# A change to a kernel

A Trainium2 kernel in Tile for eight cores. Each change is traced through the code before it is run; then its result is given, and at the end why.

## The inputs

From the reference program:

~~~python
kernel_name = 'mk_seq_preln_d2_jaxref_r8_c53f82'
~~~

The reference program's inputs, by name, type and shape, before any split over the cores:

~~~text
L0_attn_x: bfloat16 [2, 1024, 256]
L0_attn_Wq: bfloat16 [256, 256]
L0_attn_Wk: bfloat16 [256, 256]
L0_attn_Wv: bfloat16 [256, 256]
L0_attn_Wo: bfloat16 [256, 256]
L0_ffn_weight: bfloat16 [256, 256]
L0_ffn_gamma: bfloat16 [256]
L0_ffn_beta: bfloat16 [256]
L0_ffn_ln_weight: bfloat16 [256]
L0_ffn_ln_bias: bfloat16 [256]
L1_attn_W_Q: bfloat16 [16, 256, 128]
L1_attn_W_K: bfloat16 [16, 256, 128]
L1_attn_W_V: bfloat16 [16, 256, 128]
L1_attn_W_O: bfloat16 [16, 128, 256]
L1_attn_b_Q: bfloat16 [16, 128]
L1_attn_b_K: bfloat16 [16, 128]
L1_attn_b_V: bfloat16 [16, 128]
L1_attn_b_O: bfloat16 [256]
L1_ffn_gate_weight: bfloat16 [64, 256]
L1_ffn_Wg: bfloat16 [64, 176, 256]
L1_ffn_Wu: bfloat16 [64, 176, 256]
L1_ffn_Wd: bfloat16 [64, 256, 176]
L1_ffn_Sg: bfloat16 [352, 256]
L1_ffn_Su: bfloat16 [352, 256]
L1_ffn_Sd: bfloat16 [256, 352]
~~~

## The kernel

This version passes the check below. Parts that the changes do not touch are left out, as marked.

~~~python
import math
from contextlib import ExitStack
import numpy as np
import ml_dtypes
import concourse.bass as bass
from concourse import mybir
from concourse.kernels.custom_comms.mesh import (
    tile_mesh_allgather_device,
    tile_mesh_alltoall_device,
)
F32, F16, BF16 = mybir.dt.float32, mybir.dt.float16, mybir.dt.bfloat16
Act = mybir.ActivationFunctionType
Alu = mybir.AluOpType
X = mybir.AxisListType.X
from concourse.libnrt import PhysicalAddress, get_dma_mask_from_physical, logical_to_physical_core_id
from concourse.kernels.custom_comms.operand import DstId, remote_transfer
GROUPS = [list(range(8))]
def _engines(me, targets):
    reach = [get_dma_mask_from_physical(me, t) & 0xFFFF for t in targets]
    if len(targets) == 1:
        return reach
    per = 16 // len(targets)
# ... lines 23 to 30 left out
class P2P:
    def __init__(self, tc, shared, nsem=1, stream=None):
        self.tc, self.nsem, self.shared = tc, nsem, list(shared)
        self.cm = tc.collective(replica_groups=GROUPS, shared_outs=self.shared, sems=nsem + 1, stream=stream)
    def __enter__(self):
        self.cc = self.cm.__enter__()
        self.passed = self.cc.remote_sem_update_broadcast(self.cc.sems[self.nsem]).ins
        self.first = True
        return self
    def __exit__(self, *a):
        return self.cm.__exit__(*a)
    def send(self, plan, local=None):
        tc, cc = self.tc, self.cc
        for arm in tc.SwitchCoreId([mybir.EngineType.Pool], n=256):
            rank = arm.logical % 8
            base = arm.logical - rank
            par = arm.node_id_4 & 1
            todo = plan(rank)
            phys = [logical_to_physical_core_id(base + x[0], par, trn_type="TRN2") for x in todo]
            if not todo:
                tc.nc.gpsimd.memset(self.idle, 0.0)
                continue
            masks = _engines(arm.pa.phys % 128, phys)
            tr = []
            for (r, src, dst, sem), ph, m in zip(todo, phys, masks):
                pa = PhysicalAddress.from_phys(ph)
                tr.append(remote_transfer(dst_ids=[DstId(rid=pa.rid, pnc=pa.pnc)], dma_engine_mask=m, remote_sem=cc.sems[sem].sem, src=src, dst=dst))
            cc.remote_dma_fused(tr, local_sem=None if local is None else cc.sems[local])
    def sent(self, sem, n, bufs):
        self.cc.wait_inc(self.cc.sems[sem], n, acquire_for_writing=bufs, block_collective=True)
    def wait(self, sem, n, bufs, ns=None):
        self.cc.wait_inc(self.cc.sems[sem], n, acquire=bufs, expected_ns=ns)
        if self.first:
            self.cc.wait_inc(self.cc.sems[self.nsem], self.passed.remote_sem_inc(), acquire=bufs)
            self.first = False
EPS = 1e-5
DBG = None
# ... lines 68 to 92 left out
    same = ee[:, None] == ee[None, :]
# ... lines 94 to 110 left out
def kernel(tc, ins, outs):
    nc = tc.nc
    V, S, T, G, DMA = nc.vector, nc.scalar, nc.tensor, nc.gpsimd, nc.sync
# ... lines 114 to 117 left out
    cp = tc.tile_pool(name="consts", bufs=1)
    sp = tc.tile_pool(name="sb", bufs=1)
    with cp as cpool, sp as sb, ExitStack() as stack, ExitStack() as stack2:
        PS = {}
        def phase(**tags):
            stack.close()
            PS.clear()
            PS.update(tags)
            PS["pool"] = stack.enter_context(tc.tile_pool(name="ps" + "_".join(tags), bufs=1, space=bass.MemoryType.PSUM, reuse_waits="tile"))
        def pt_(tag, shape, dt, name):
            return PS["pool"].tile(shape, dt, name=name, tag=tag, bufs=PS[tag])
# ... lines 129 to 134 left out
        def st(shape, dt, name, **kw):
            return sb.tile(shape, dt, name=name, tag=share.get(name, name), **kw)
        def wk(shape, dt, name):
            return sb.tile(shape, dt, name=name, tag="wk", bufs=8)
        def big(shape, dt, name):
            return pt_("big", shape, dt, name)
        def one(shape, dt, name):
            return pt_("one", shape, dt, name)
        def acc(shape, dt, name):
            return pt_("acc", shape, dt, name)
        def wps(shape, dt, name):
            return pt_("wps", shape, dt, name)
        def dbg(name, ap):
            if DBG is not None and name in DBG:
                nc.sync.dma_start(out=DBG[name](nc, ap), in_=ap)
        S.preload_act_table_set("natural_log_exp_and_others")
        C = {}
        dts = {"id16": F16, "iota": F16, "sel": F32, "id32": F32, "rope": F32, "rows": F16, "slot": F32}
        data = _consts()
        def load_const(k, q=None):
            a = data[k]
            d = nc.inline_tensor(a, name="c_" + k)
            t = cpool.tile([128, a.shape[1]], dts.get(k, BF16), name="k_" + k, tag="k_" + k)
            (q or DMA).dma_start(out=t[:], in_=d[:, :])
            C[k] = t
# ... lines 160 to 177 left out
        wf_sb = st([128, 2, 256], BF16, "wf_sb")
        DMA.dma_start(out=wf_sb[:], in_=ins["L0_ffn_weight"].rearrange("(t p) d -> p t d", p=128))
        gb = st([128, 3, 256], BF16, "gb")
        for i, n in enumerate(("L0_ffn_ln_weight", "L0_ffn_ln_bias", "L1_attn_b_O")):
            DMA.dma_start(out=gb[:, i, :], in_=ins[n][:].rearrange("(o d) -> o d", o=1).broadcast_to([128, 256]))
        gbo = st([128, 2, 2], BF16, "gbo")
# ... lines 184 to 216 left out
        onesbf = cpool.tile([128, 128], BF16, name="onesbf", tag="onesbf")
        V.memset(onesbf[:], 1.0)
        ones1 = cpool.tile([1, 128], F32, name="ones1", tag="ones1")
        V.memset(ones1[:], 1.0)
        lnsc = cpool.tile([128, 1], F32, name="lnsc", tag="lnsc")
        V.memset(lnsc[:], math.log(0.0625))
        epst = cpool.tile([128, 2], F32, name="epst", tag="epst")
        V.memset(epst[:, 0:1], EPS)
        V.memset(epst[:, 1:2], EPS * EPS)
        def layernorm(src, dst, nt, nm, double=False):
            st6 = st([128, nt, 6], F32, nm + "_s6")
            mv = st([128, nt, 2], F32, nm + "_mv")
# ... lines 229 to 241 left out
        phase(sa=3, zt=1, ms=1)
        rope = C["rope"][:].rearrange("p (t c d) -> p t c d", t=8, c=2)
        QK = st([128, 8, 2, 4, 32], F16, "QK")
        va = st([128, 8, 4, 32], F16, "va")
# ... lines 246 to 262 left out
        QT = st([128, 1024], F16, "QT")
        KT = st([128, 1024], F16, "KT")
        for g in range(2):
# ... lines 266 to 270 left out
            S.copy(out=xT[:, 0, 512 * g : 512 * g + 512], in_=px[:, 0])
            (V.tensor_copy if g == 0 else S.copy)(out=xT[:, 1, 512 * g : 512 * g + 512], in_=px[:, 1])
            if g == 0:
                wT = st([128, 2, 192], F16, "wT")
                pw = pt_("sa", [128, 2, 192], F16, "pw")
                for i in range(3):
                    for k in range(2):
# ... lines 278 to 281 left out
            for t in range(4 * g, 4 * g + 4):
                V.bn_aggr(out=mv0[:, t, :], in_=st0[:, t, :])
            S.activation(out=lv0[:, tt], in_=mv0[:, tt, 1], func=Act.Ln, bias=epst[:, 0:1])
            S.activation(out=rs0[:, tt], in_=lv0[:, tt], func=Act.Exp, scale=-0.5)
            V.tensor_tensor(out=ropeS[:, tt], in0=rope[:, tt], in1=rs0[:, tt].unsqueeze(2).unsqueeze(3).broadcast_to([128, 4, 2, 16]), op=Alu.mult)
            pq = pt_("sa", [128, 4, 256], F32, "pq")
            for t in range(4):
                for k in range(2):
                    T.matmul(pq[:, t, 0:192], xT[:, k, 128 * (4 * g + t) : 128 * (4 * g + t) + 128], wT[:, k, :], start=(k == 0), stop=(k == 1))
            t1 = sb.tile([128, 4, 128], F16, name="rt1", tag="rt1", bufs=1)
            t2 = sb.tile([128, 4, 128], F16, name="rt2", tag="rt2", bufs=1)
            V.tensor_tensor(
                out=t1[:].rearrange("p t (h d) -> p t h d", d=16),
                in0=pq[:, :, 0:128].rearrange("p t (h d) -> p t h d", d=16),
                in1=ropeS[:, tt, 0, :].unsqueeze(2).broadcast_to([128, 4, 8, 16]),
                op=Alu.mult,
            )
            pv2 = pq[:, :, 0:128].rearrange("p t (h j c) -> p t h j c", j=8, c=2)
            t2v = t2[:].rearrange("p t (h j c) -> p t h j c", j=8, c=2)
            sv = ropeS[:, tt, 1, :].rearrange("p t (j c) -> p t j c", c=2)
            for c in range(2):
                V.tensor_tensor(out=t2v[:, :, :, :, c], in0=pv2[:, :, :, :, 1 - c], in1=sv[:, :, :, c].unsqueeze(2).broadcast_to([128, 4, 8, 8]), op=Alu.mult)
            V.tensor_tensor(
                out=QK[:, tt, :, :, 0:16].rearrange("p t c h d -> p (t c h) d"),
                in0=t1[:].rearrange("p t (h d) -> p (t h) d", d=16),
                in1=t2[:].rearrange("p t (h d) -> p (t h) d", d=16),
                op=Alu.add,
            )
            V.tensor_tensor(
                out=va[:, tt, :, 0:16],
                in0=pq[:, :, 128:192].rearrange("p t (h d) -> p t h d", d=16),
                in1=rs0[:, tt].unsqueeze(2).unsqueeze(3).broadcast_to([128, 4, 4, 16]),
                op=Alu.mult,
            )
            for c, d in ((0, QT), (1, KT)):
                p = pt_("ms", [128, 512], F16, "pqk")
                for t in range(4):
                    T.transpose(p[:, 128 * t : 128 * t + 128], QK[:, 4 * g + t, c].rearrange("p h d -> p (h d)"), C["id16"][:])
                S.copy(out=d[:, 512 * g : 512 * g + 512], in_=p[:])
        sq = st([128, 64, 16], F16, "sq")
        qk16 = QK[:].rearrange("p t c h d -> p (t c h) d")[:, :, 0:16]
        V.tensor_tensor(out=sq[:], in0=qk16, in1=qk16, op=Alu.mult)
        n2 = st([128, 8, 2, 4], F32, "n2")
        V.tensor_reduce(out=n2[:].rearrange("p t c h -> p (t c h)"), in_=sq[:], axis=X, op=Alu.add)
        n2m = st([128, 8], F32, "n2m")
        V.tensor_reduce(out=n2m[:], in_=n2[:].rearrange("p t c h -> p (c h) t"), axis=X, op=Alu.max)
        pnb = pt_("ms", [4, 2, 128], F32, "pnb")
        for c in range(2):
            T.transpose(pnb[:, c, :], n2m[:, 4 * c : 4 * c + 4], C["id32"][:])
        nb = st([4, 2], F32, "nb")
        V.tensor_reduce(out=nb[:], in_=pnb[:], axis=X, op=Alu.max)
        nbp = st([4, 1], F32, "nbp")
        V.tensor_tensor(out=nbp[:], in0=nb[:, 0:1], in1=nb[:, 1:2], op=Alu.mult)
        pnb = pt_("ms", [1, 4], F32, "pnb1")
        T.transpose(pnb[:], nbp[:], C["id32"][:4, :4])
        nb1 = st([1, 1], F32, "nb1")
        V.tensor_reduce(out=nb1[:], in_=pnb[:], axis=X, op=Alu.max)
        flag = st([1, 1], mybir.dt.int32, "flag")
        V.tensor_scalar(out=flag[:], in0=nb1[:], scalar1=1600.0, scalar2=None, op0=Alu.is_gt)
        sendA = st([128, 4, 256], F16, "sendA")
        aS = st([128, 4, 256], F16, "aS")
        xA = stack2.enter_context(P2P(tc, [aS[:]]))
        def attention(Q, pdt, safe):
            pend = []
            def values(b, kp, pp, zt):
                for c in range(2):
                    k = 2 * kp + c
                    o = 128 * c if kp == b else 0
                    for j in range(4):
                        T.matmul(zt[32 * j : 32 * j + 32, o:256], va[:, k, j, :], pp[j // 2][:, j % 2, 256 * c : 256 * c + 256 - o], start=(k == 0), stop=(k == 2 * b + 1), tile_position=(0, 32 * j))
            def finish(b, zt):
                zs = sb.tile([128, 256], F32, name="zs", tag="zs", bufs=2)
                V.tensor_copy(out=zs[:], in_=zt[:])
                bc = pt_("ms", [128, 256], F32, "bc")
                T.matmul(bc[:], C["sel"][:], zs[:], start=True, stop=True)
                lr = sb.tile([128, 256], F32, name="lr", tag="lr", bufs=1)
                S.activation(out=lr[:], in_=bc[:], func=Act.Ln, scale=0.0625)
                rr = sb.tile([128, 256], F32, name="rr", tag="rr", bufs=1)
                S.activation(out=rr[:], in_=lr[:], func=Act.Exp, scale=-1.0, bias=lnsc[:, 0:1])
                V.tensor_tensor(out=sendA[:, b, :], in0=zs[:], in1=rr[:], op=Alu.mult)
            def flush(n):
                while len(pend) > n:
                    f, a = pend.pop(0)
                    f(*a)
            for b in range(4):
                q0 = 256 * b
                zt = pt_("zt", [128, 256], F32, "zt")
                for kp in range(b + 1):
                    diag = kp == b
                    pp = []
                    for jp in range(2):
                        s = pt_("sa", [128, 2, 512], F32, "s0t")
                        if diag and safe:
                            for jj in range(2):
                                T.matmul(s[:, jj, 0:384], C["idbf"][:], C["maskT"][:], start=True, stop=False)
                        for c in range(2):
                            k = 2 * kp + c
                            o = 128 * c if diag else 0
                            for jj in range(2):
                                r = slice(64 * jp + 32 * jj, 64 * jp + 32 * jj + 32)
                                T.matmul(s[:, jj, 256 * c : 256 * c + 256 - o], KT[r, 128 * k : 128 * k + 128], Q[r, q0 + o : q0 + 256], start=not (diag and safe), stop=not (diag and safe) or c == 1)
                        n = 384 if diag else 512
                        p = wk([128, 2, 512], pdt, "p0")
                        S.activation(out=p[:, :, 0:n], in_=s[:, :, 0:n], func=Act.Exp)
                        if diag and not safe:
                            pv = p[:].rearrange("p j (c n) -> p j c n", c=2)[:, :, :, 0:128]
                            V.tensor_tensor(out=pv, in0=pv, in1=C["triu"][:].unsqueeze(1).unsqueeze(1).broadcast_to([128, 2, 2, 128]), op=Alu.mult)
                        pp.append(p)
                        if jp == 0:
                            flush(0)
                    pend.append((values, (b, kp, pp, zt)))
                pend.append((finish, (b, zt)))
            flush(0)
        def pps(shape, dt, name):
            return pt_("pp" if "pp" in PS else "ms", shape, dt, name)
        def pcopy(out, in_):
            e = late["eng"]
            (e.copy if e is S else e.tensor_copy)(out=out, in_=in_)
        WoT = st([128, 4, 256], BF16, "WoT")
        WcT = st([128, 2, 256], F16, "WcT")
# ... lines 402 to 408 left out
        G.memset(wop[:], 0.0)
        Wc = st([128, 2, 256], F16, "Wc")
        col = st([128, 2], F32, "col")
        def prep_wo():
            V.tensor_copy(out=wop[:, :, :, 0:16], in_=wo_sb[:].rearrange("p t (h d) -> p t h d", d=16))
            pw = pps([128, 4, 256], BF16, "pwo")
            for g in range(4):
                for t in range(2):
                    T.transpose(pw[:, g, 128 * t : 128 * t + 128], wop[:, t, 4 * g : 4 * g + 4, :].rearrange("p h d -> p (h d)"), C["idbf"][:])
            V.tensor_copy(out=WoT[:], in_=pw[:])
        def prep_scale():
            wm = st([128, 1], F32, "wm")
            V.tensor_reduce(out=wm[:], in_=wf_sb[:].rearrange("p t d -> p (t d)"), axis=X, op=Alu.max, apply_absolute_value=True)
            pm = pps([1, 128], F32, "pm")
            T.transpose(pm[:], wm[:], C["id32"][:])
            wm1 = st([1, 1], F32, "wm1")
            V.tensor_reduce(out=wm1[:], in_=pm[:], axis=X, op=Alu.max)
            pm2 = pps([128, 1], F32, "pm2")
            T.matmul(pm2[:], ones1[:], wm1[:], start=True, stop=True)
            gm = st([128, 2], F32, "gm")
            V.tensor_copy(out=gm[:], in_=gbo[:, 0, :])
            V.tensor_scalar(out=gm[:], in0=gm[:], scalar1=pm2[:, 0:1], scalar2=None, op0=Alu.mult)
            sgn = st([128, 2, 256], BF16, "sgn")
            S.activation(out=sgn[:], in_=wf_sb[:], func=Act.Sign)
            aw = st([128, 2, 256], F32, "aw")
            sw_ = st([128, 2, 2], F32, "sw_")
            for i in range(2):
                V.tensor_tensor(out=aw[:], in0=sgn[:], in1=gb[:, i : i + 1, :].broadcast_to([128, 2, 256]), op=Alu.mult)
                V.tensor_reduce(out=sw_[:, i, :], in_=aw[:], axis=X, op=Alu.add)
                if i == 0:
                    V.tensor_scalar(out=sw_[:, 0, :], in0=sw_[:, 0, :], scalar1=-1.0 / 256, scalar2=None, op0=Alu.mult)
                    for t in range(2):
                        V.tensor_scalar(out=Wc[:, t, :], in0=aw[:, t, :], scalar1=sw_[:, 0, t : t + 1], scalar2=gm[:, t : t + 1], op0=Alu.add, op1=Alu.mult)
            V.tensor_tensor(out=col[:], in0=sw_[:, 1, :], in1=gm[:], op=Alu.mult)
            V.tensor_tensor(out=col[:], in0=col[:], in1=gbo[:, 1, :], op=Alu.add)
        def prep_wc():
            pw = pps([128, 2, 256], F16, "pwf")
            for k in range(2):
                for t in range(2):
                    T.transpose(pw[:, k, 128 * t : 128 * t + 128], Wc[:, t, 128 * k : 128 * k + 128], C["id16"][:])
            V.tensor_copy(out=WcT[:], in_=pw[:])
            cbl = st([128, 2, 128], F32, "cbl")
            for t in range(2):
                V.tensor_scalar(out=cbl[:, t, :], in0=onesbf[:], scalar1=col[:, t : t + 1], scalar2=None, op0=Alu.mult)
            pc_ = pps([128, 256], F32, "pcb")
            for t in range(2):
                T.matmul(pc_[:, 128 * t : 128 * t + 128], cbl[:, t, :], C["id32"][:], start=True, stop=True)
            V.tensor_copy(out=cB[:], in_=pc_[:])
        def prep_gate():
            pw = pps([128, 2, 64], F16, "pwg")
            gsum = st([64, 1], F32, "gsum")
            V.tensor_reduce(out=gsum[:], in_=gate_sb[:], axis=X, op=Alu.add)
            V.tensor_scalar(out=gsum[:], in0=gsum[:], scalar1=1.0 / 256, scalar2=None, op0=Alu.mult)
            gatec = st([64, 256], F16, "gatec")
            V.tensor_scalar(out=gatec[:], in0=gate_sb[:], scalar1=gsum[:, 0:1], scalar2=None, op0=Alu.subtract)
            for k in range(2):
                T.transpose(pw[:, k, :], gatec[:, 128 * k : 128 * k + 128], C["id16"][:64, :64])
            pcopy(out=gateT[:], in_=pw[:])
        def prep_sg(k):
            pw = pps([128, 2, 4, 88], BF16, "pws")
            for i in range(2):
                for t in range(4):
                    T.transpose(pw[:, i, t, :], sg_sb[:, i, t, 128 * k : 128 * k + 128], late["id"][:88, :88])
            pcopy(out=SgT[:, k], in_=pw[:])
        def prep_sd():
            pw = pps([88, 4, 256], BF16, "pwsd")
            for t in range(4):
                for hh_ in range(2):
                    T.transpose(pw[:, t, 128 * hh_ : 128 * hh_ + 128], sd_sb[:, hh_, 88 * t : 88 * t + 88], late["id"][:])
            pcopy(out=SdT[:], in_=pw[:])
        def prep_e(e):
            pw = pps([128, 2, 2, 2, 88], BF16, "pwe")
            for k in range(2):
                for i in range(2):
                    for t in range(2):
                        T.transpose(pw[:, k, i, t, :], wg_sb[:, i, e, t, 128 * k : 128 * k + 128], late["id"][:88, :88])
            pcopy(out=WgT[:, e], in_=pw[:])
        def prep_d(e):
            pw = pps([88, 2, 2, 256], BF16, "pwd")
            for j in range(2):
                for t in range(2):
                    for hh_ in range(2):
                        T.transpose(pw[:, j, t, 128 * hh_ : 128 * hh_ + 128], wd_sb[:, e + j, hh_, 88 * t : 88 * t + 88], late["id"][:])
            pcopy(out=WdT[:, e : e + 2], in_=pw[:])
        late = {}
        prep = [prep_wo, prep_scale, prep_wc, prep_gate, lambda: prep_sg(0), lambda: prep_sg(1), prep_sd]
        for e in range(8):
            prep.append(lambda e=e: prep_e(e))
            if e % 2:
                prep.append(lambda e=e: prep_d(e - 1))
        attention(QT, BF16, False)
        for f in prep[:3]:
            f()
        unsafe = nc.values_load(flag[0:1, 0:1], min_val=0, max_val=1)
        with tc.If(unsafe > 0):
            QA = st([128, 1024], F16, "QA")
            for i in range(8):
                n = 128 * (i + 1)
                for j in range(4):
                    r = slice(32 * j, 32 * j + 32)
                    s = pt_("sa", [128, 1024], F32, "s0")
                    for c0 in range(0, n, 512):
                        c1 = min(n, c0 + 512)
                        T.matmul(s[:, c0:c1], QT[r, 128 * i : 128 * i + 128], KT[r, c0:c1], start=True, stop=c1 != n)
                    T.matmul(s[:, n - 128 : n], C["idbf"][:], C["mask"][:], start=False, stop=True)
                    V.tensor_reduce(out=QK[:, i, 0, j, 16:17], in_=s[:, 0:n], axis=X, op=Alu.max, negate=True)
                p = pt_("ms", [128, 128], F16, "pqa")
                T.transpose(p[:], QK[:, i, 0].rearrange("p h d -> p (h d)"), C["id16"][:])
                S.copy(out=QA[:, 128 * i : 128 * i + 128], in_=p[:])
            attention(QA, BF16, True)
        xA.send(lambda r: [(r // 4 * 4 + d, sendA[:, d, :], aS[:, r % 4, :], 0) for d in range(4)])
        order_ = tc.manual_schedule(engines={mybir.EngineType.PE, mybir.EngineType.DVE, mybir.EngineType.Activation})
        order_.__enter__()
        late["id"] = sb.tile([128, 128], BF16, name="idl", tag="lr", bufs=1)
        V.tensor_copy(out=late["id"][:], in_=C["idbf"][:])
        side = prep[3:]
        def beside(n, engines):
            for k in range(n):
                if side:
                    late["eng"] = engines[k % len(engines)]
                    side.pop(0)()
        beside(4, (V, S))
        xA.wait(0, 16, [aS[:]])
        stack2.close()
        phase(one=3, pp=4)
        pxT = one([128, 2, 256], F32, "pxT")
        for k in range(2):
            for t in range(2):
                T.matmul(pxT[:, k, 128 * t : 128 * t + 128], xo[:, t, 128 * k : 128 * k + 128], C["idbf"][:], start=(t == 0), stop=False)
            for g in range(4):
                T.matmul(pxT[:, k, :], WoT[:, g, 128 * k : 128 * k + 128], aS[:, g, :], start=False, stop=(g == 3))
        x1T = st([128, 2, 256], F16, "hhT")
        S.copy(out=x1T[:], in_=pxT[:])
# ... lines 542 to 545 left out
        x1 = st([128, 2, 256], F32, "x1")
        V.tensor_tensor(out=x1[:], in0=px[:], in1=xo[:], op=Alu.add)
        px = one([128, 2, 256], F32, "px2")
        for t in range(2):
            for k in range(2):
                T.matmul(px[:, t, :], x1T[:, k, 128 * t : 128 * t + 128], WcT[:, k, :], start=(k == 0), stop=(k == 1))
        beside(2, (S,))
        def stats(src, nm, during, double=False):
            st6 = st([128, 2, 6], F32, nm + "_s6")
            mv = st([128, 2, 2], F32, nm + "_mv")
# ... lines 556 to 561 left out
            if double:
                S.activation(out=lv[:], in_=mv[:, :, 1], func=Act.Ln, scale=1.0 + EPS, bias=epst[:, 1:2])
            else:
                S.activation(out=lv[:], in_=mv[:, :, 1], func=Act.Ln, bias=epst[:, 0:1])
            S.activation(out=rs[:], in_=lv[:], func=Act.Exp, scale=-0.5)
            during()
            return mv, rs
        x1b = st([128, 2, 256], F32, "x1b")
        mv, rs = stats(x1[:], "ln1", lambda: V.tensor_tensor(out=x1b[:], in0=x1[:], in1=cB[:].unsqueeze(1).broadcast_to([128, 2, 256]), op=Alu.add), double=True)
        x2 = st([128, 2, 256], F32, "x2")
        for t in range(2):
# ... lines 573 to 584 left out
        V.tensor_copy(out=sendH[:], in_=p[:].rearrange("p k t -> p (k t)"))
# ... lines 586 to 594 left out
        V.tensor_copy(out=bqf[:], in_=bqk[:])
        inv = 1.0 / math.sqrt(128.0)
        bqs = st([128, 4], F32, "bqs")
        V.tensor_scalar(out=bqs[:], in0=bqf[:, 0, :], scalar1=inv, scalar2=None, op0=Alu.mult)
# ... lines 599 to 603 left out
        def project_qk(h):
            for c, dst in ((1, k1), (0, q1)):
                p = big([128, 1024], F32, "pqk1")
                for n in range(2):
                    for k in range(2):
                        T.matmul(p[:, 512 * n : 512 * n + 512], wqk[c][:, h, k, :], recvH[:, 2 * n : 2 * n + 2, k, :], start=(k == 0), stop=(k == 1))
                if c == 0:
                    S.activation(out=dst[:, h, :], in_=p[:], func=Act.Identity, scale=inv, bias=bqs[:, h : h + 1])
                elif h % 2:
                    S.activation(out=dst[:, h, :], in_=p[:], func=Act.Identity, bias=bqf[:, 1, h : h + 1])
                else:
                    V.tensor_scalar(out=dst[:, h, :], in0=p[:], scalar1=bqf[:, 1, h : h + 1], scalar2=None, op0=Alu.add)
        def project_v(t):
            p = one([128, 512], F32, "pv1")
            for k in range(2):
                T.matmul(p[:], recvH[:, t // 2, k, 128 * (t % 2) : 128 * (t % 2) + 128], wqk[2][:, :, k, :], start=(k == 0), stop=(k == 1))
            V.tensor_tensor(out=v1[:, t, :], in0=p[:], in1=bV[:].rearrange("p h e -> p (h e)"), op=Alu.add)
# ... lines 621 to 623 left out
        def scores(m):
            i, hs = units[m]
            n = 128 * (i + 1)
            s = sS[m] = big([128, 1024], F32, "s1")
            for j, h in enumerate(hs):
                o = 1024 // len(hs) * j
                for c0 in range(0, n, 512):
                    c1 = min(n, c0 + 512)
                    last = c1 == n
                    T.matmul(s[:, o + c0 : o + c1], q1[:, h, 128 * i : 128 * i + 128], k1[:, h, c0:c1], start=True, stop=not last)
                    if last:
                        T.matmul(s[:, o + n - 128 : o + n], C["idbf"][:], C["mask"][:], start=False, stop=True)
        def rowmax(m):
            i, hs = units[m]
            n = 128 * (i + 1)
            nm = sM[m] = sb.tile([128, 4], F32, name="nm", tag="nm", bufs=6)
            if len(hs) == 1:
                V.tensor_reduce(out=nm[:, 0:1], in_=sS[m][:, 0:n], axis=X, op=Alu.max, negate=True)
            else:
                V.tensor_reduce(out=nm[:, 0 : len(hs)], in_=sS[m][:].rearrange("p (j n) -> p j n", j=len(hs))[:, :, 0:n], axis=X, op=Alu.max, negate=True)
        def probs(m):
            i, hs = units[m]
            n = 128 * (i + 1)
            if hs[0] == 0:
                sR[i] = sb.tile([128, 4], F32, name="rs", tag="rs", bufs=4)
            P = sP[m] = wk([128, 1024], F16, "P")
            s, nm = sS.pop(m), sM.pop(m)
            for j, h in enumerate(hs):
                S.activation(out=P[:, n * j : n * j + n], in_=s[:, 1024 // len(hs) * j : 1024 // len(hs) * j + n], func=Act.Exp, bias=nm[:, j : j + 1], accum_out=sR[i][:, h : h + 1])
        def flip(m):
            i, hs = units[m]
            pt = one([128, 1024], F16, "pt1")
            P = sP.pop(m)
            for k in range((i + 1) * len(hs)):
                T.transpose(pt[:, 128 * k : 128 * k + 128], P[:, 128 * k : 128 * k + 128], C["id16"][:])
            sPT[m] = pt
        def unload(m):
            i, hs = units[m]
            n = 128 * (i + 1) * len(hs)
            PT = wk([128, 1024], F16, "PT")
            (S.copy if m % 3 == 1 else V.tensor_copy)(out=PT[:, 0:n], in_=sPT[m][:, 0:n])
            sPT[m] = PT
        def values1(m):
            i, hs = units[m]
            if hs[0] == 0:
                sZ[i] = acc([128, 4, 128], F32, "pz")
            PT = sPT.pop(m)
            for j, h in enumerate(hs):
                for k in range(i + 1):
                    o = 128 * ((i + 1) * j + k)
                    T.matmul(sZ[i][:, h, :], PT[:, o : o + 128], v1[:, k, 128 * h : 128 * h + 128], start=(k == 0), stop=(k == i))
        def norm(i):
            rc = sb.tile([128, 4], F32, name="rc", tag="rc", bufs=2)
            V.reciprocal(out=rc[:], in_=sR.pop(i)[:])
            sN[i] = sb.tile([128, 4, 128], F16, name="zn", tag="zn", bufs=2)
            V.tensor_tensor(out=sN[i][:], in0=sZ[i][:], in1=rc[:].unsqueeze(2).broadcast_to([128, 4, 128]), op=Alu.mult)
        def zflip(i):
            pzt = (wps if i > 1 else one)([128, 4, 128], F16, "pzt")
            for h in range(4):
                T.transpose(pzt[:, h, :], sN[i][:, h, :], C["id16"][:])
            sZT[i] = sb.tile([128, 4, 128], F16, name="zT", tag="zT", bufs=2)
            S.copy(out=sZT[i][:], in_=pzt[:])
        def project(i):
            po = (wps if i > 1 else big)([128, 256], F32, "po")
            for h in range(4):
                T.matmul(po[:], sZT[i][:, h, :], wO[:, h, :], start=(h == 0), stop=(h == 3))
            S.copy(out=sendB[:, i // 2, i % 2, :], in_=po[:])
            if i % 2 == 0:
                xB.send(lambda r: [(r // 4 * 4 + i // 2, sendB[:, i // 2], recvB[:, r % 4], 0)])
        N = len(units)
        done = lambda m: 0 <= m < N and units[m][1][-1] == 3
        E_ = mybir.EngineType
        with tc.manual_schedule(engines={E_.PE, E_.DVE, E_.Activation}):
# ... lines 697 to 720 left out
        def gt(shape, dt, name):
            return pt_("g", shape, dt, name)
        def mt(shape, dt, name):
            return pt_("m", shape, dt, name)
# ... lines 725 to 734 left out
        S.copy(out=x3T[:], in_=pxT[:])
# ... lines 736 to 748 left out
        S.copy(out=lg[:], in_=pl[:])
        gs = st([128, 2, 8], F32, "gs")
        V.tensor_reduce(out=gs[:], in_=pl[:].rearrange("p t (g e) -> p t g e", e=8), axis=X, op=Alu.max)
# ... lines 752 to 755 left out
        V.scalar_tensor_tensor(out=nmx[:], in0=t8[:, :, 0], scalar=-1.0, in1=rs[:], op0=Alu.mult, op1=Alu.mult)
# ... lines 757 to 761 left out
        V.tensor_tensor(out=pen[:], in0=gs[:], in1=t8[:, :, 2:3].broadcast_to([128, 2, 8]), op=Alu.is_lt)
        ml = st([128, 2, 8, 8], F32, "ml")
        V.scalar_tensor_tensor(out=ml[:], in0=pen[:].unsqueeze(3).broadcast_to([128, 2, 8, 8]), scalar=-1e30, in1=lg[:].rearrange("p t (g e) -> p t g e", e=8), op0=Alu.mult, op1=Alu.add)
# ... lines 765 to 769 left out
        V.reciprocal(out=er[:], in_=es[:])
        sw = st([128, 2, 64], F32, "sw")
        V.tensor_tensor(out=sw[:], in0=mlv, in1=e8[:, :, 5:6].broadcast_to([128, 2, 64]), op=Alu.is_ge)
        wl = st([128, 2, 64], F32, "wl")
        V.tensor_tensor(out=wl[:], in0=ee[:], in1=er[:].unsqueeze(2).broadcast_to([128, 2, 64]), op=Alu.mult)
# ... lines 775 to 790 left out
        S.copy(out=hfT[:], in_=p[:])
        sact = st([88, 4, 256], F16, "sact")
        for t in range(4):
# ... lines 794 to 797 left out
            sil = sb.tile([88, 256], F32, name="sil", tag="sil", bufs=2)
# ... lines 799 to 808 left out
        V.tensor_tensor(out=x4v, in0=p[:], in1=x2b[:], op=Alu.add)
        V.tensor_tensor(out=x4v, in0=px3[:], in1=x4v, op=Alu.add)
        W = recvW[:].rearrange("p r t e -> p (r t e)")
        M = st([128, 128], BF16, "M")
        V.tensor_scalar(out=M[:], in0=W, scalar1=0.0, scalar2=None, op0=Alu.is_gt)
        w16 = st([128, 16, 8], F16, "w16")
        S.copy(out=w16[:].rearrange("p t e -> p (t e)"), in_=W)
        scB = [sb.tile([128, 1024], F16, name="scB", tag=t_) for t_ in ("va", "sendA")]
        wB = [sb.tile([128, 1024], F16, name="wB", tag=t_) for t_ in ("aS", "WoT")]
        def to_rows(src, dst):
            pT = pt_("c", [128, 128], F16, "pT")
            T.transpose(pT[:], src, C["id16"][:])
            sT = sb.tile([128, 128], F16, name="sT", tag="sT", bufs=2)
            S.copy(out=sT[:], in_=pT[:])
            for q in range(4):
                pr = pt_("c", [128, 4, 128], F32, "pr")
                for t in range(4):
                    T.matmul(pr[:, t, :], rows[:, 4 * q + t, :], sT[:], start=True, stop=True)
                S.copy(out=dst[q // 2][:, 512 * (q % 2) : 512 * (q % 2) + 512], in_=pr[:].rearrange("p t k -> p (t k)"))
# ... lines 828 to 831 left out
        V.tensor_copy(out=csb[:], in_=pcs[:])
# ... lines 833 to 839 left out
        V.scalar_tensor_tensor(out=scv, in0=ppos[:, 0, :], scalar=96.0, in1=M[:], op0=Alu.min, op1=Alu.mult)
        c95 = st([128, 16, 8], F16, "c95")
        g95 = st([128, 16, 8], F16, "g95")
        V.tensor_scalar(out=c95[:], in0=sc[:], scalar1=96.0, scalar2=None, op0=Alu.is_equal)
        V.scalar_tensor_tensor(out=g95[:].rearrange("p t e -> p (t e)"), in0=ppos[:, 1, :], scalar=0.0, in1=c95[:].rearrange("p t e -> p (t e)"), op0=Alu.is_equal, op1=Alu.mult)
        iota = C["iota"][:].rearrange("p (s e) -> p s e", e=8)
        pb = [[gt([128, 384], F32, "pb") for _ in range(2)] for _ in range(2)]
        U5 = sb.tile([128, 5, 2, 96, 8], F16, name="U5", tag="wg_sb")
        U = [U5[:, g] for g in range(5)] + [sb.tile([128, 2, 96, 8], F16, name="U" + n, tag=n)[:] for n in ("wd_sb", "sg_sb", "L0b")]
# ... lines 849 to 868 left out
        CT = [[None, None] for _ in range(6)]
        dead = ["wk"] * 8 + ["l1_W_Q", "l1_W_K", "l1_W_V", "l1_WO"]
        def build_C(c, hf_):
            tag = dead[2 * c + hf_]
            t_ = CT[c][hf_] = sb.tile([128, 1024], F16, name="CT", tag=tag, bufs=8 if tag == "wk" else 1)
            V.tensor_scalar(out=t_[:], in0=scB[hf_][:], scalar1=C["slot"][:, c : c + 1], scalar2=None, op0=Alu.is_equal)
            V.tensor_tensor(out=t_[:], in0=t_[:], in1=wB[hf_][:], op=Alu.mult)
# ... lines 876 to 885 left out
        S.copy(out=bufT[:, :, 96, :], in_=bufT[:, :, 0, :])
        eoT = st([128, 2, 96, 8], F16, "eoT")
        acs = {}
        def up(e):
            p = gt([88, 2, 2, 96], F32, "pgu")
            for i in range(2):
                for t in range(2):
                    for k in range(2):
                        T.matmul(p[:, i, t, :], WgT[:, e, k, i, t, :], bufT[:, k, 1:97, e], start=(k == 0), stop=(k == 1))
            sil = sb.tile([88, 2, 96], F32, name="esil", tag="esil", bufs=3)
            S.activation(out=sil[:], in_=p[:, 0], func=Act.Silu)
            acs[e] = sb.tile([88, 2, 96], F16, name="eact", tag="eact", bufs=3)
            V.tensor_tensor(out=acs[e][:], in0=p[:, 1], in1=sil[:], op=Alu.mult)
        def down(e):
            pd = mt([128, 2, 96], F32, "pd")
            for h in range(2):
                for t in range(2):
                    T.matmul(pd[:, h, :], WdT[:, e, t, 128 * h : 128 * h + 128], acs[e][:, t, :], start=(t == 0), stop=(t == 1))
            (V.tensor_copy if e % 2 else S.copy)(out=eoT[:, :, :, e], in_=pd[:])
# ... lines 905 to 935 left out
        py = mt([128, 256], F32, "pyf")
# ... lines 937 to 940 left out
        V.tensor_tensor(out=y4[:], in0=recvY[:, 0:4, 256:512], in1=recvY[:, 4:8, 256:512], op=Alu.add)
        V.tensor_tensor(out=y2[:], in0=y4[:, 0:2, :], in1=y4[:, 2:4, :], op=Alu.add)
        V.tensor_tensor(out=y2[:, 0, :], in0=y2[:, 0, :], in1=y2[:, 1, :], op=Alu.add)
        V.tensor_tensor(out=xf[:, 256:512], in0=y2[:, 0, :], in1=x4[:, 256:512], op=Alu.add)
        V.tensor_tensor(out=xf[:, 0:256], in0=py[:], in1=x4[:, 0:256], op=Alu.add)
        of = out.rearrange("b s d -> (b s) d").rearrange("(r t p) d -> p r t d", p=128, t=2)
        xY.send(lambda r: [(0, xf[:], recvO[:, r, :], r)] if r else [])
        xY.sent(8, 96, [sendY[:]])
        with tc.If(pid == 0):
            for t in range(2):
                (nc.sync if t else nc.scalar).dma_start(out=of[:, 0, t], in_=xf[:, 256 * t : 256 * t + 256])
            for r in (4, 5, 6, 7, 1, 2, 3):
                xY.wait(r, 16 if r < 4 else 8, [recvO[:, r, :]])
                (nc.sync if r % 2 else nc.scalar).dma_start(out=of[:, r], in_=recvO[:, r, :].rearrange("p (t d) -> p t d", t=2))
        stack2.close()
~~~

## The check

Each version is built for the chip and then run in the instruction-level simulator with its race detector on. The run must end, and the outputs must be finite and agree with the reference within bounds. A version can fail by a data race, a semaphore race, a deadlock, NaN or inf, wrong values, a read of memory that it has not written, or a refusal by the build. The simulator fills memory that was never written with NaN and refuses most reads of bytes that still belong to an earlier tile. Tile gives a tile its slot at its first write; tiles of one tag take their slots in the order in which the code first writes them, while other ready work may be reordered; a deadlock over slots is found when the kernel is built. The race detector takes semaphore waits and drains, with what follows from them, as order. Queue order serves between TensorE's matmuls and transposes, except in the row-tile case below; on another engine it does not order a compute instruction's write after an earlier compute instruction's read, whatever the distance. It also counts as data races, when nothing orders them, two engines on one PSUM bank and 32-partition quadrant, reads included; two matmuls from different row tiles of one tiling mode into one bank and quadrant; and two Pool instructions in which different Q7 cores both read or both write the same 16 partitions, the cores being counted from each operand's start partition. A wait on an engine's compute instruction covers its earlier compute instructions. Most reads of SBUF or PSUM bytes last written under another tensor's name are refused, padding included.

## Change 1, to the kernel above

~~~diff
--- before.py
+++ after.py
@@ -318,80 +318,100 @@
                 for t in range(4):
                     T.transpose(p[:, 128 * t : 128 * t + 128], QK[:, 4 * g + t, c].rearrange("p h d -> p (h d)"), C["id16"][:])
                 S.copy(out=d[:, 512 * g : 512 * g + 512], in_=p[:])
-        sq = st([128, 64, 16], F16, "sq")
-        qk16 = QK[:].rearrange("p t c h d -> p (t c h) d")[:, :, 0:16]
-        V.tensor_tensor(out=sq[:], in0=qk16, in1=qk16, op=Alu.mult)
-        n2 = st([128, 8, 2, 4], F32, "n2")
-        V.tensor_reduce(out=n2[:].rearrange("p t c h -> p (t c h)"), in_=sq[:], axis=X, op=Alu.add)
-        n2m = st([128, 8], F32, "n2m")
-        V.tensor_reduce(out=n2m[:], in_=n2[:].rearrange("p t c h -> p (c h) t"), axis=X, op=Alu.max)
-        pnb = pt_("ms", [4, 2, 128], F32, "pnb")
-        for c in range(2):
-            T.transpose(pnb[:, c, :], n2m[:, 4 * c : 4 * c + 4], C["id32"][:])
-        nb = st([4, 2], F32, "nb")
-        V.tensor_reduce(out=nb[:], in_=pnb[:], axis=X, op=Alu.max)
-        nbp = st([4, 1], F32, "nbp")
-        V.tensor_tensor(out=nbp[:], in0=nb[:, 0:1], in1=nb[:, 1:2], op=Alu.mult)
-        pnb = pt_("ms", [1, 4], F32, "pnb1")
-        T.transpose(pnb[:], nbp[:], C["id32"][:4, :4])
-        nb1 = st([1, 1], F32, "nb1")
-        V.tensor_reduce(out=nb1[:], in_=pnb[:], axis=X, op=Alu.max)
         flag = st([1, 1], mybir.dt.int32, "flag")
-        V.tensor_scalar(out=flag[:], in0=nb1[:], scalar1=1600.0, scalar2=None, op0=Alu.is_gt)
+        B = {}
+        def bound0():
+            sq = B["sq"] = st([128, 64, 16], F16, "sq")
+            qk16 = QK[:].rearrange("p t c h d -> p (t c h) d")[:, :, 0:16]
+            V.tensor_tensor(out=sq[:], in0=qk16, in1=qk16, op=Alu.mult)
+        def bound1():
+            n2 = B["n2"] = st([128, 8, 2, 4], F32, "n2")
+            V.tensor_reduce(out=n2[:].rearrange("p t c h -> p (t c h)"), in_=B["sq"][:], axis=X, op=Alu.add)
+        def bound2():
+            n2m = B["n2m"] = st([128, 8], F32, "n2m")
+            V.tensor_reduce(out=n2m[:], in_=B["n2"][:].rearrange("p t c h -> p (c h) t"), axis=X, op=Alu.max)
+        def bound3():
+            pnb = pt_("ms", [4, 2, 128], F32, "pnb")
+            for c in range(2):
+                T.transpose(pnb[:, c, :], B["n2m"][:, 4 * c : 4 * c + 4], C["id32"][:])
+            nb = st([4, 2], F32, "nb")
+            V.tensor_reduce(out=nb[:], in_=pnb[:], axis=X, op=Alu.max)
+            nbp = B["nbp"] = st([4, 1], F32, "nbp")
+            V.tensor_tensor(out=nbp[:], in0=nb[:, 0:1], in1=nb[:, 1:2], op=Alu.mult)
+        def bound4():
+            pnb = pt_("ms", [1, 4], F32, "pnb1")
+            T.transpose(pnb[:], B["nbp"][:], C["id32"][:4, :4])
+            nb1 = st([1, 1], F32, "nb1")
+            V.tensor_reduce(out=nb1[:], in_=pnb[:], axis=X, op=Alu.max)
+            V.tensor_scalar(out=flag[:], in0=nb1[:], scalar1=1600.0, scalar2=None, op0=Alu.is_gt)
         sendA = st([128, 4, 256], F16, "sendA")
         aS = st([128, 4, 256], F16, "aS")
         xA = stack2.enter_context(P2P(tc, [aS[:]]))
-        def attention(Q, pdt, safe):
-            pend = []
-            def values(b, kp, pp, zt):
+        def attention(Q, pdt, safe, side):
+            items = [(b, kp, jp) for b in range(4) for kp in [b] + list(range(b)) for jp in range(2)]
+            N = len(items)
+            sc_, zts, bcs = {}, {}, {}
+            def scores0(m):
+                b, kp, jp = items[m]
+                diag = kp == b
+                n = 384 if diag else 512
+                s = pt_("sa", [128, 2, 512], F32, "s0t")
+                if diag and safe:
+                    for jj in range(2):
+                        T.matmul(s[:, jj, 0:384], C["idbf"][:], C["maskT"][:], start=True, stop=False)
                 for c in range(2):
                     k = 2 * kp + c
+                    o = 128 * c if diag else 0
+                    for jj in range(2):
+                        r = slice(64 * jp + 32 * jj, 64 * jp + 32 * jj + 32)
+                        T.matmul(s[:, jj, 256 * c : 256 * c + 256 - o], KT[r, 128 * k : 128 * k + 128], Q[r, 256 * b + o : 256 * b + 256], start=not (diag and safe), stop=not (diag and safe) or c == 1)
+                p = sc_[m] = wk([128, 2, 512], pdt, "p0")
+                S.activation(out=p[:, :, 0:n], in_=s[:, :, 0:n], func=Act.Exp)
+            def causal(m):
+                b, kp, jp = items[m]
+                if kp == b and not safe:
+                    pv = sc_[m][:].rearrange("p j (c n) -> p j c n", c=2)[:, :, :, 0:128]
+                    V.tensor_tensor(out=pv, in0=pv, in1=C["triu"][:].unsqueeze(1).unsqueeze(1).broadcast_to([128, 2, 2, 128]), op=Alu.mult)
+            def values(m):
+                b, kp, jp = items[m]
+                if kp == b and jp == 0:
+                    zts[b] = pt_("zt", [128, 256], F32, "zt")
+                for c in range(2):
                     o = 128 * c if kp == b else 0
-                    for j in range(4):
-                        T.matmul(zt[32 * j : 32 * j + 32, o:256], va[:, k, j, :], pp[j // 2][:, j % 2, 256 * c : 256 * c + 256 - o], start=(k == 0), stop=(k == 2 * b + 1), tile_position=(0, 32 * j))
-            def finish(b, zt):
-                zs = sb.tile([128, 256], F32, name="zs", tag="zs", bufs=2)
-                V.tensor_copy(out=zs[:], in_=zt[:])
+                    for jj in range(2):
+                        j = 2 * jp + jj
+                        T.matmul(zts[b][32 * j : 32 * j + 32, o:256], va[:, 2 * kp + c, j, :], sc_[m][:, jj, 256 * c : 256 * c + 256 - o], start=(kp == b and c == 0), stop=(c == 1 and (kp == b - 1 or b == 0)), tile_position=(0, 32 * j))
+                if last(m):
+                    zs = bcs[b] = sb.tile([128, 256], F32, name="zs", tag="zs", bufs=2)
+                    V.tensor_copy(out=zs[:], in_=zts[b][:])
+            def last(m):
+                return 0 <= m < N and (m + 1 == N or items[m + 1][0] != items[m][0])
+            def sums(b):
+                zs = bcs[b]
                 bc = pt_("ms", [128, 256], F32, "bc")
                 T.matmul(bc[:], C["sel"][:], zs[:], start=True, stop=True)
+                bcs[b] = (zs, bc)
+            def divide(b):
+                zs, bc = bcs[b]
                 lr = sb.tile([128, 256], F32, name="lr", tag="lr", bufs=1)
                 S.activation(out=lr[:], in_=bc[:], func=Act.Ln, scale=0.0625)
                 rr = sb.tile([128, 256], F32, name="rr", tag="rr", bufs=1)
                 S.activation(out=rr[:], in_=lr[:], func=Act.Exp, scale=-1.0, bias=lnsc[:, 0:1])
                 V.tensor_tensor(out=sendA[:, b, :], in0=zs[:], in1=rr[:], op=Alu.mult)
-            def flush(n):
-                while len(pend) > n:
-                    f, a = pend.pop(0)
-                    f(*a)
-            for b in range(4):
-                q0 = 256 * b
-                zt = pt_("zt", [128, 256], F32, "zt")
-                for kp in range(b + 1):
-                    diag = kp == b
-                    pp = []
-                    for jp in range(2):
-                        s = pt_("sa", [128, 2, 512], F32, "s0t")
-                        if diag and safe:
-                            for jj in range(2):
-                                T.matmul(s[:, jj, 0:384], C["idbf"][:], C["maskT"][:], start=True, stop=False)
-                        for c in range(2):
-                            k = 2 * kp + c
-                            o = 128 * c if diag else 0
-                            for jj in range(2):
-                                r = slice(64 * jp + 32 * jj, 64 * jp + 32 * jj + 32)
-                                T.matmul(s[:, jj, 256 * c : 256 * c + 256 - o], KT[r, 128 * k : 128 * k + 128], Q[r, q0 + o : q0 + 256], start=not (diag and safe), stop=not (diag and safe) or c == 1)
-                        n = 384 if diag else 512
-                        p = wk([128, 2, 512], pdt, "p0")
-                        S.activation(out=p[:, :, 0:n], in_=s[:, :, 0:n], func=Act.Exp)
-                        if diag and not safe:
-                            pv = p[:].rearrange("p j (c n) -> p j c n", c=2)[:, :, :, 0:128]
-                            V.tensor_tensor(out=pv, in0=pv, in1=C["triu"][:].unsqueeze(1).unsqueeze(1).broadcast_to([128, 2, 2, 128]), op=Alu.mult)
-                        pp.append(p)
-                        if jp == 0:
-                            flush(0)
-                    pend.append((values, (b, kp, pp, zt)))
-                pend.append((finish, (b, zt)))
-            flush(0)
+            for m in range(-2, N + 2):
+                if 0 <= m + 2 < N:
+                    scores0(m + 2)
+                if 0 <= m + 1 < N:
+                    causal(m + 1)
+                if 0 <= m < N:
+                    values(m)
+                if last(m - 1):
+                    sums(items[m - 1][0])
+                if last(m - 2) and m - 2 < N - 1:
+                    divide(items[m - 2][0])
+                for f in side.get(m, ()):
+                    f()
+            divide(3)
         def pps(shape, dt, name):
             return pt_("pp" if "pp" in PS else "ms", shape, dt, name)
         def pcopy(out, in_):
@@ -409,50 +429,56 @@
         G.memset(wop[:], 0.0)
         Wc = st([128, 2, 256], F16, "Wc")
         col = st([128, 2], F32, "col")
-        def prep_wo():
+        wm = st([128, 1], F32, "wm")
+        wm1 = st([1, 1], F32, "wm1")
+        gm = st([128, 2], F32, "gm")
+        sgn = st([128, 2, 256], BF16, "sgn")
+        sw_ = st([128, 2, 2], F32, "sw_")
+        def wo0():
             V.tensor_copy(out=wop[:, :, :, 0:16], in_=wo_sb[:].rearrange("p t (h d) -> p t h d", d=16))
+            V.tensor_copy(out=gm[:], in_=gbo[:, 0, :])
+        def wo1():
             pw = pps([128, 4, 256], BF16, "pwo")
             for g in range(4):
                 for t in range(2):
                     T.transpose(pw[:, g, 128 * t : 128 * t + 128], wop[:, t, 4 * g : 4 * g + 4, :].rearrange("p h d -> p (h d)"), C["idbf"][:])
             V.tensor_copy(out=WoT[:], in_=pw[:])
-        def prep_scale():
-            wm = st([128, 1], F32, "wm")
+        def scale0():
             V.tensor_reduce(out=wm[:], in_=wf_sb[:].rearrange("p t d -> p (t d)"), axis=X, op=Alu.max, apply_absolute_value=True)
+            S.activation(out=sgn[:], in_=wf_sb[:], func=Act.Sign)
+        def scale1():
             pm = pps([1, 128], F32, "pm")
             T.transpose(pm[:], wm[:], C["id32"][:])
-            wm1 = st([1, 1], F32, "wm1")
             V.tensor_reduce(out=wm1[:], in_=pm[:], axis=X, op=Alu.max)
+        def scale2():
             pm2 = pps([128, 1], F32, "pm2")
             T.matmul(pm2[:], ones1[:], wm1[:], start=True, stop=True)
-            gm = st([128, 2], F32, "gm")
-            V.tensor_copy(out=gm[:], in_=gbo[:, 0, :])
             V.tensor_scalar(out=gm[:], in0=gm[:], scalar1=pm2[:, 0:1], scalar2=None, op0=Alu.mult)
-            sgn = st([128, 2, 256], BF16, "sgn")
-            S.activation(out=sgn[:], in_=wf_sb[:], func=Act.Sign)
-            aw = st([128, 2, 256], F32, "aw")
-            sw_ = st([128, 2, 2], F32, "sw_")
-            for i in range(2):
-                V.tensor_tensor(out=aw[:], in0=sgn[:], in1=gb[:, i : i + 1, :].broadcast_to([128, 2, 256]), op=Alu.mult)
-                V.tensor_reduce(out=sw_[:, i, :], in_=aw[:], axis=X, op=Alu.add)
-                if i == 0:
-                    V.tensor_scalar(out=sw_[:, 0, :], in0=sw_[:, 0, :], scalar1=-1.0 / 256, scalar2=None, op0=Alu.mult)
-                    for t in range(2):
-                        V.tensor_scalar(out=Wc[:, t, :], in0=aw[:, t, :], scalar1=sw_[:, 0, t : t + 1], scalar2=gm[:, t : t + 1], op0=Alu.add, op1=Alu.mult)
-            V.tensor_tensor(out=col[:], in0=sw_[:, 1, :], in1=gm[:], op=Alu.mult)
-            V.tensor_tensor(out=col[:], in0=col[:], in1=gbo[:, 1, :], op=Alu.add)
-        def prep_wc():
+        def signs(i):
+            aw = B["aw"] = st([128, 2, 256], F32, "aw")
+            V.tensor_tensor(out=aw[:], in0=sgn[:], in1=gb[:, i : i + 1, :].broadcast_to([128, 2, 256]), op=Alu.mult)
+        def signsum(i):
+            V.tensor_reduce(out=sw_[:, i, :], in_=B["aw"][:], axis=X, op=Alu.add)
+        def wc0():
+            V.tensor_scalar(out=sw_[:, 0, :], in0=sw_[:, 0, :], scalar1=-1.0 / 256, scalar2=None, op0=Alu.mult)
+            for t in range(2):
+                V.tensor_scalar(out=Wc[:, t, :], in0=B["aw"][:, t, :], scalar1=sw_[:, 0, t : t + 1], scalar2=gm[:, t : t + 1], op0=Alu.add, op1=Alu.mult)
+        def wc1():
             pw = pps([128, 2, 256], F16, "pwf")
             for k in range(2):
                 for t in range(2):
                     T.transpose(pw[:, k, 128 * t : 128 * t + 128], Wc[:, t, 128 * k : 128 * k + 128], C["id16"][:])
             V.tensor_copy(out=WcT[:], in_=pw[:])
-            cbl = st([128, 2, 128], F32, "cbl")
+        def cb0():
+            V.tensor_tensor(out=col[:], in0=sw_[:, 1, :], in1=gm[:], op=Alu.mult)
+            V.tensor_tensor(out=col[:], in0=col[:], in1=gbo[:, 1, :], op=Alu.add)
+            cbl = B["cbl"] = st([128, 2, 128], F32, "cbl")
             for t in range(2):
                 V.tensor_scalar(out=cbl[:, t, :], in0=onesbf[:], scalar1=col[:, t : t + 1], scalar2=None, op0=Alu.mult)
+        def cb1():
             pc_ = pps([128, 256], F32, "pcb")
             for t in range(2):
-                T.matmul(pc_[:, 128 * t : 128 * t + 128], cbl[:, t, :], C["id32"][:], start=True, stop=True)
+                T.matmul(pc_[:, 128 * t : 128 * t + 128], B["cbl"][:, t, :], C["id32"][:], start=True, stop=True)
             V.tensor_copy(out=cB[:], in_=pc_[:])
         def prep_gate():
             pw = pps([128, 2, 64], F16, "pwg")
@@ -491,14 +517,17 @@
                         T.transpose(pw[:, j, t, 128 * hh_ : 128 * hh_ + 128], wd_sb[:, e + j, hh_, 88 * t : 88 * t + 88], late["id"][:])
             pcopy(out=WdT[:, e : e + 2], in_=pw[:])
         late = {}
-        prep = [prep_wo, prep_scale, prep_wc, prep_gate, lambda: prep_sg(0), lambda: prep_sg(1), prep_sd]
+        prep = [prep_gate, lambda: prep_sg(0), lambda: prep_sg(1), prep_sd]
         for e in range(8):
             prep.append(lambda e=e: prep_e(e))
             if e % 2:
                 prep.append(lambda e=e: prep_d(e - 1))
-        attention(QT, BF16, False)
-        for f in prep[:3]:
-            f()
+        order0 = tc.manual_schedule(engines={mybir.EngineType.PE, mybir.EngineType.DVE, mybir.EngineType.Activation})
+        with order0:
+            attention(QT, BF16, False, {
+                1: [wo0], 2: [scale0], 3: [wo1], 4: [scale1], 5: [scale2], 6: [bound0], 7: [bound1], 8: [bound2, lambda: signs(0)], 9: [bound3, lambda: signsum(0)],
+                10: [wc0, bound4], 11: [lambda: signs(1)], 13: [lambda: signsum(1)], 14: [wc1, cb0], 16: [cb1],
+            })
         unsafe = nc.values_load(flag[0:1, 0:1], min_val=0, max_val=1)
         with tc.If(unsafe > 0):
             QA = st([128, 1024], F16, "QA")
@@ -515,13 +544,13 @@
                 p = pt_("ms", [128, 128], F16, "pqa")
                 T.transpose(p[:], QK[:, i, 0].rearrange("p h d -> p (h d)"), C["id16"][:])
                 S.copy(out=QA[:, 128 * i : 128 * i + 128], in_=p[:])
-            attention(QA, BF16, True)
+            attention(QA, BF16, True, {})
         xA.send(lambda r: [(r // 4 * 4 + d, sendA[:, d, :], aS[:, r % 4, :], 0) for d in range(4)])
         order_ = tc.manual_schedule(engines={mybir.EngineType.PE, mybir.EngineType.DVE, mybir.EngineType.Activation})
         order_.__enter__()
         late["id"] = sb.tile([128, 128], BF16, name="idl", tag="lr", bufs=1)
         V.tensor_copy(out=late["id"][:], in_=C["idbf"][:])
-        side = prep[3:]
+        side = prep
         def beside(n, engines):
             for k in range(n):
                 if side:
~~~

### Trace

**Step 1. The diff, hunk by hunk.**
- Hunk 1a: the norm bound (`sq`, `n2`, `n2m`, `pnb`, `nb`, `nbp`, `nb1`) becomes `bound0`..`bound4`, with tiles passed through dict `B`. `flag` is created first. PSUM tag `ms`.
- Hunk 1b: `attention` becomes a pipeline over `items`, diagonal block first. Tags are `sa` (3), `zt` (1), `ms` (1), `wk` (8), `zs` (2), `lr`/`rr` (1).
- Hunk 2: `prep_wo`, `prep_scale` and `prep_wc` are cut into `wo0`..`cb1`. `wm`, `wm1`, `gm`, `sgn` and `sw_` are created earlier. `aw` becomes two tiles of one tag.
- Hunk 3: `prep` loses its first three entries. `attention(QT...)` runs inside `order0`, a manual schedule of PE, DVE and Activation, with the side table.
- Hunk 4: the `If` call passes `{}`, and `side = prep` replaces `prep[3:]`.

**Step 2. The item list and the loop bounds.**
`for kp in [b] + list(range(b))` with two `jp` gives 2+4+6+8 = 20 items: b=0 is 0..1, b=1 is 2..5, b=2 is 6..11, b=3 is 12..19.
`m` runs -2..21. At m=-2 only `scores0(0)` runs. At m=-1: `scores0(1)`, `causal(0)`. At m=0: `scores0(2)`, `causal(1)`, `values(0)`. At m=18 and 19 no scores remain. `last` is true at 1, 5, 11, 19.
So `sums` falls at m=2, 6, 12, 20 and `divide` at m=3, 7, 13. At m=21, `m - 2 < N - 1` is 19 < 19, false, and `divide(3)` after the loop takes that block. Each block is divided exactly once. `last(-3)` and `last(20)` are cut off by `0 <= m < N`.

**Step 3. Does the new accumulation order keep the sum whole?**
`start=(kp == b and c == 0)` comes first for each j, with o=0, so it writes all 256 columns of quadrant j. The diagonal c=1 adds onto columns 128:256, whose bits are set.
For b=1, items 2 and 3 (kp=1) open quadrants 0,1 and then 2,3. Items 4 and 5 (kp=0) add, with stop at `kp == b - 1`. For b=0, stop falls on its own c=1.
The Trainium skill's PSUM page says that `first_mm` clears only the bank × quadrants written, so j=2's start does not disturb j=0's open group. Each head's numerator and denominator are complete when `zs` is copied after item 19 (or 1, 5, 11).
The diagonal p is read at 0:256 and 256:384. Scores wrote exactly those and Exp covers 0:384, so nothing unwritten is read.

**Step 4. Is the mask in place before use?**
`causal(m + 1)` precedes `values(m)`, so `values(m)` reads a tile masked one iteration earlier. The view c=2, n=256, `[0:128]` selects 0:128 and 256:384, the two diagonal blocks. The masking is right.

**Step 5. Does the one `ms` bank deadlock in a fixed order?**
`bc` is written in `sums` and read by Ln only in `divide`, one iteration later. A side function taking `ms` in between would hold PE waiting for that Ln. Ln stands behind the next Exp on Activation, and that Exp needs PE scores behind the blocked transpose. That would be a cycle.
The windows are the side lists at m=2, 6, 12, and 20 with 21. At 2 it is `scale0`: a reduce and a Sign, no PSUM. At 6 it is `bound0`: SBUF only. At 12, 20 and 21 there is none.
The users of `ms` are wo1 (3), scale1 (4), scale2 (5), bound3 (9), bound4 (10), wc1 (14) and cb1 (16). At m=3, `divide` precedes the side list, so Ln(0) is queued before `wo1`. Every one of these tiles is read by a DVE instruction in the same function. The table keeps clear of every window.

**Step 6. The other slots in that fixed order.**
`sa`: item m+2 takes the slot of item m-1, whose Exp is earlier on Activation.
`wk`: at most three of the eight are live.
`zt`: b=1's first write is `values(2)`, after the `zs` copy issued in `values(1)`; the same holds at 6 and 12.
`zs`: two slots; `zs`(b) is last read in `divide(b)`, well before b+2.
`lr` and `rr`: consumed within `divide`. Each release precedes the next claim in code order, so no circular wait arises.
`sgn`, `sq`, `aw` and `cbl` go through `share.get(name, name)`, whose map is among the lines left out; without it a cross-name conflict cannot be established.

**Step 7. The side work's data order.**
`gm`: copied at 1, scaled by `pm2` at 5, read at 10 and 14.
`wm` is reduced at 2, transposed at 4, and `wm1` is used at 5. `sgn` is written at 2 and read at 8 and 11.
`aw`(0): written at 8, summed at 9, read by `wc0` at 10. `aw`(1) is written at 11 and summed at 13. `B["aw"]` is rebound only after `wc0`.
`Wc` is written at 10 and transposed at 14. `col` and `cbl` are at 14, and `cbl` is used at 16.
`sq` 6, `n2` 7, `n2m` 8, `nbp` 9, `flag` 10, and `values_load` follows the block. `wop`'s memset on Pool stands in code before the call. All written before read, by the same names.

Could the second `aw` race with `wc0`'s read of the first, both being DVE work? It claims a slot whose release depends on the old tile's accessors, and Tile supplies those waits. `rt1` has the same DVE-to-DVE turnover with `bufs=1`. That is ordered by tracked dependence rather than by queue position.

**Step 8. PSUM rows and banks.**
In `scores0` a bank is one jj, and both c use the same 32-row slice, so the score matmuls of one tile never mix row tiles in a bank. Item m+2 and item m-1 do have opposite jp, hence different row tiles in one reused bank. The claim waits for Exp(m-1), which itself waited for those matmuls. The PSUM page's rule that software must synchronise different row tiles is met by that chain.
`values` uses column tiles on disjoint quadrants, which that page permits in one bank.
`pwo` is 4×256×2 = 2048 bytes, one bank. The total is 3×2+1+1 = 8 banks, unchanged.

**Step 9. The `If` branch and the rest.**
`attention(QA, BF16, True, {})` repeats the loop without manual order. Tags are still claimed in code order, and no chain of `zt`, `zs`, `ms`, `lr`, `rr` runs backwards. In `safe` mode, on the diagonal items, the mask opens 0:384 and each score adds to it. `QK` column 16 is written only here, after `bound0` read columns 0:16.
`pps` is defined after `attention` but before the call. The dropped `prep` entries are all covered by the side table (wo, scale, wc, cb), so `WoT`, `WcT` and `cB` are written before use. `beside(4, ...)` still meets gate, sg, sg, sd first.

**Step 10. Weighing.**
No fault follows from the printed lines. The riskiest new access is `bc` held across an iteration in the single `ms` bank. It is closed by the side table's having no PSUM user at m=2, 6, 12, 20, 21 and by `divide` preceding the side list. The residual risk is the unseen `share` map under the new order. The forecast is that the version passes.

Verdict before the run: it passes the check (chance of passing: 82 in 100).

### Result

The version passed the check.

## Why change 1 passed

A near version deadlocked:

~~~text
concourse.bass_interp.DeadlockException: Deadlock detected!
Tile pm2_490 (needed by I-491, InstMatmult from kernel.py::455) is waiting for a slot of tag 'ms' of pool 'pssa_zt_ms' (bufs=1); all of that tag's slots are held by bc_486.
If the tiles on a line above must be live at the same time, raise bufs= for their tag or give some of them another tag.
Core 0, ins I-492, InstTensorScalarPtr from kernel.py::456 deadlocked waiting for instruction I-491, InstMatmult from kernel.py::455 to complete in instruction I-492
Core 0, ins I-494, InstMatmult from kernel.py::367 deadlocked waiting for instruction I-491, InstMatmult from kernel.py::455 to start in instruction I-494
[cut]
~~~

From that version to this one:

~~~diff
--- before.py
+++ after.py
@@ -526,6 +526,6 @@
         with order0:
             attention(QT, BF16, False, {
-                1: [wo0], 2: [scale0], 3: [wo1], 4: [scale1], 6: [bound0, scale2], 7: [bound1], 8: [bound2, lambda: signs(0)], 9: [bound3, lambda: signsum(0)],
-                10: [wc0, bound4], 11: [lambda: signs(1)], 12: [wc1], 13: [lambda: signsum(1)], 14: [cb0], 16: [cb1],
+                1: [wo0], 2: [scale0], 3: [wo1], 4: [scale1], 5: [scale2], 6: [bound0], 7: [bound1], 8: [bound2, lambda: signs(0)], 9: [bound3, lambda: signsum(0)],
+                10: [wc0, bound4], 11: [lambda: signs(1)], 13: [lambda: signsum(1)], 14: [wc1, cb0], 16: [cb1],
             })
         unsafe = nc.values_load(flag[0:1, 0:1], min_val=0, max_val=1)
~~~

The weakest place is the single `ms` bank (`bufs=1`). `sums` writes `bc` at m = 2, 6, 12 and 20. Its only reader, the Ln in `divide`, is issued at m = 3, 7, 13 and after the loop. Tile gives a slot at first write, and `manual_schedule` fixes the order on PE, DVE and Activation. A side function that writes an `ms` tile inside such a window therefore stops PE on `bc`. In the first three windows the Ln stands behind the next iteration's Exp, whose scores stand behind the stopped PE instruction. The last scores are issued at m = 17, so this cycle does not close in the window at 20.

The near version had `6: [bound0, scale2]`. After `sums(1)` at m = 6, `scale2` claims `pm2`. The message says `pm2_490` waits for tag `ms`, held by `bc_486`; the later I-494 waits for matmul I-491 to start, likely the next scores. The cycle is found at build, so nothing reaches a chip.

The passing table has `5: [scale2], 6: [bound0]`, with `wc1` moved from 12 to 14. Then m = 2 and 6 hold only SBUF work, and 12 and 20 hold none. At m = 3 `divide` runs before `wo1`. The old `wc1` at 12 lay in the third window in the same way; the message names only `pm2`, so that one was not run on its own. The rule comes from the code and the message.

The trace in hindsight. The forecast was right, and step 5 decided it: it listed the windows 2, 6, 12 and 20, matched them with the side lists, and described the very cycle that the near version met. Step 9 has one false claim: "`QK` column 16 is written only here". The transposes of `QK[:, 4 * g + t, c]` into `QT` and `KT` read all 32 columns before the `If`, so column 16 is written earlier too, in lines left out; the conclusion about `bound0` still stands. Step 5 also draws its cycle for all four windows, but at 20 no later Exp stands before the Ln, so that window is safe from this cycle in any case. The item count of 20, the slots and the 8 banks recount correctly. The doubt in steps 6 and 10 about the unseen `share` map is settled for this check.

To carry over. When work is slotted into a manually ordered pipeline, list for each single-slot tag the iterations between a tile's write and the issue of its last reader, and check that no slotted function claims that tag inside them.
